# Causal masking of the row-maximum scores moved from a TensorE accumulate to a fused VectorE add-and-reduce

A Trainium2 kernel in raw Bass, reviewed for correctness before it was run.

## The reference

~~~python
import numpy as np
import jax
import jax.numpy as jnp
def _softmax(x, axis=-1):
    return jax.nn.softmax(x, axis=axis)
def _gelu(x):
    return jax.nn.gelu(x, approximate=True)
def _silu(x):
    return jax.nn.silu(x)
def _sigmoid(x):
    return jax.nn.sigmoid(x)
def _layernorm(x, axis=-1, eps=1e-5):
    m = jnp.mean(x, axis=axis, keepdims=True)
    v = jnp.var(x, axis=axis, keepdims=True)
    return (x - m) / jnp.sqrt(v + eps)
def _scatter_add(tgt, idx, src, axis=0):
    return tgt.at[idx].add(src)
def _segment_sum(src, seg, n):
    return jax.ops.segment_sum(src, seg, n)
kernel_name = 'mk_prb_d1_jaxref_1024_081cb2'
def setup_inputs(seed: int = 0):
    np.random.seed(seed)
    _w = jnp.asarray
    def _L0_attn_setup():
        import jax, jax.numpy as jnp
        import numpy as np
        import math
        B, T, C = (2, 2048, 1024)
        H = 16
        D = C // H
        def alibi_slopes(n_heads):
            start = 2.0 ** (-2.0 ** (-(math.log2(n_heads) - 3)))
            return jnp.asarray([start * start ** i for i in range(n_heads)], dtype=jnp.float32)
        key = jax.random.key(seed)
        ks = jax.random.split(key, 6)
        x = jax.random.normal(ks[0], (B, T, C), dtype=jnp.float32)
        W_attn = jax.random.normal(ks[1], (C, 3 * C), dtype=jnp.float32) * 0.02
        b_attn = jnp.zeros((3 * C,), dtype=jnp.float32)
        W_proj = jax.random.normal(ks[2], (C, C), dtype=jnp.float32) * 0.02
        b_proj = jnp.zeros((C,), dtype=jnp.float32)
        temperature = jnp.ones((1,), dtype=jnp.float32) * 2.0
        return {'x': x, 'W_attn': W_attn, 'b_attn': b_attn, 'W_proj': W_proj, 'b_proj': b_proj, 'temperature': temperature}
    _L0_attn_in = _L0_attn_setup()
    def _L0_ffn_setup():
        import jax, jax.numpy as jnp
        import numpy as np
        DIM = 1024
        HIDDEN = 3072
        SCALE = 1.0 / 127.0
        def _dequant(w_int, dtype):
            return w_int.astype(dtype) * jnp.asarray(SCALE, dtype)
        key = jax.random.key(seed)
        k_x, k_g, k_u, k_d = jax.random.split(key, 4)
        x = jax.random.normal(k_x, (4, 2048, DIM), dtype=jnp.float32)
        w_gate = jax.random.randint(k_g, (HIDDEN, DIM), -127, 128, dtype=jnp.int32)
        w_up = jax.random.randint(k_u, (HIDDEN, DIM), -127, 128, dtype=jnp.int32)
        w_down = jax.random.randint(k_d, (DIM, HIDDEN), -127, 128, dtype=jnp.int32)
        return {'x': x, 'w_gate': w_gate, 'w_up': w_up, 'w_down': w_down}
    _L0_ffn_in = _L0_ffn_setup()
    _d = {
        "L0_attn_x": _L0_attn_in["x"],
        "L0_attn_W_attn": _L0_attn_in["W_attn"],
        "L0_attn_b_attn": _L0_attn_in["b_attn"],
        "L0_attn_W_proj": _L0_attn_in["W_proj"],
        "L0_attn_b_proj": _L0_attn_in["b_proj"],
        "L0_attn_temperature": _L0_attn_in["temperature"],
        "L0_ffn_w_gate": _L0_ffn_in["w_gate"],
        "L0_ffn_w_up": _L0_ffn_in["w_up"],
        "L0_ffn_w_down": _L0_ffn_in["w_down"],
    }
    _x0 = _d["L0_attn_x"]
    _d["L0_attn_x"] = jax.random.normal(jax.random.fold_in(jax.random.key(seed), 1), (8, 2048, 1024), dtype=_x0.dtype)
    del _x0
    return _d
def reference(L0_attn_x, L0_attn_W_attn, L0_attn_b_attn, L0_attn_W_proj, L0_attn_b_proj, L0_attn_temperature, L0_ffn_w_gate, L0_ffn_w_up, L0_ffn_w_down):
    def _L0_attn_ref(x, W_attn, b_attn, W_proj, b_proj, temperature):
        import jax, jax.numpy as jnp
        import numpy as np
        import math
        B, T, C = (2, 2048, 1024)
        H = 16
        D = C // H
        def alibi_slopes(n_heads):
            start = 2.0 ** (-2.0 ** (-(math.log2(n_heads) - 3)))
            return jnp.asarray([start * start ** i for i in range(n_heads)], dtype=jnp.float32)
        Bc, Tc, Cc = x.shape
        qkv = x @ W_attn + b_attn
        q, k, v = jnp.split(qkv, 3, axis=-1)
        q = q.reshape(Bc, Tc, H, D)
        k = k.reshape(Bc, Tc, H, D)
        v = v.reshape(Bc, Tc, H, D)
        scale = 1.0 / math.sqrt(D)
        att = jnp.einsum('bqhd,bkhd->bhqk', q, k) * scale
        att = att / temperature
        pos = jnp.arange(Tc, dtype=jnp.float32)
        rel = pos[None, :] - pos[:, None]
        slopes = alibi_slopes(H)
        bias = slopes[:, None, None] * rel[None, :, :]
        causal = pos[None, :] <= pos[:, None]
        bias = jnp.where(causal[None, :, :], bias, -jnp.inf)
        att = att + bias[None, :, :, :]
        w = jax.nn.softmax(att, axis=-1)
        y = jnp.einsum('bhqk,bkhd->bqhd', w, v).reshape(Bc, Tc, Cc)
        return y @ W_proj + b_proj
    def _L0_ffn_ref(x, w_gate, w_up, w_down):
        import jax, jax.numpy as jnp
        import numpy as np
        DIM = 1024
        HIDDEN = 3072
        SCALE = 1.0 / 127.0
        def _dequant(w_int, dtype):
            return w_int.astype(dtype) * jnp.asarray(SCALE, dtype)
        wg = _dequant(w_gate, x.dtype)
        wu = _dequant(w_up, x.dtype)
        wd = _dequant(w_down, x.dtype)
        gate = jnp.einsum('bsd,hd->bsh', x, wg)
        up = jnp.einsum('bsd,hd->bsh', x, wu)
        h = jax.nn.silu(gate) * up
        return jnp.einsum('bsh,dh->bsd', h, wd)
    x = L0_attn_x
    xn = _layernorm(x, axis=-1)
    x = x + _L0_attn_ref(xn, L0_attn_W_attn, L0_attn_b_attn, L0_attn_W_proj, L0_attn_b_proj, L0_attn_temperature) + _L0_ffn_ref(xn, L0_ffn_w_gate, L0_ffn_w_up, L0_ffn_w_down)
    return x
~~~

## The kernel before

This version passed the check below.

Parts that the change does not touch are left out, as marked.

~~~python
import contextlib
import math
import numpy as np
import ml_dtypes
import concourse.bass as bass
import concourse.mybir as mybir
from concourse.bass_utils import run_bass_kernel_spmd
from concourse.alu_op_type import AluOpType
F32 = mybir.dt.float32
BF16 = mybir.dt.bfloat16
I32 = mybir.dt.int32
AF = mybir.ActivationFunctionType
AX = mybir.AxisListType
BF = ml_dtypes.bfloat16
C = 1024
H = 16
HID = 3072
DC = C // 128
HCN = HID // 128
HCP = HCN // 2
NHP = H // 2
KS = 67
KT = 104
VW = 65
NPT = 8
LEAD = 24
NF_ATT = 88
SEMS = (
# ... lines 29 to 32 left out
    "g_set", "g_sel", "g_th", "g_s", "g_xr",
    "v_t", "v_cbq", "v_ln", "v_xn", "v_q", "v_mx", "v_mc", "v_m", "v_rc", "v_y", "v_h", "v_out",
    "a_c", "a_sd", "a_xe", "a_v", "a_k", "a_e", "a_th", "a_g", "a_b",
    "p_c", "p_xT", "p_v", "p_qk", "p_s", "p_m", "p_t", "p_av", "p_g", "p_u", "p_b", "p_d", "p_dl",
)
def score_groups():
# ... lines 39 to 59 left out
def attention_plan(sg, tg):
# ... lines 61 to 72 left out
    while n_yt < 4 * NHP:
        k = len(steps)
        S, T, A, M = [], None, [], None
        goal = LEAD + t * len(sg) / len(tg)
        ready = t < len(tg) and m_at.get(tg[t][0], k) + 2 <= k
        while s < len(sg) and len(S) < 2 and (s + 1 <= goal or not (ready or S)):
            S.append(s)
            scum += sw[s]
# ... lines 81 to 84 left out
        if ready:
            T = t
# ... lines 87 to 95 left out
                if (n // 4) % 2:
                    y_at[n] = k + 3
                    todo_y.append(n)
            a += 1
        if qk_half:
            M = ("qk", qk, 1)
            qk, qk_half = qk + 1, 0
            misc_free = k + 2
        elif k >= misc_free:
            if todo_m and (scum >= m_from[todo_m[0]][0] or s == len(sg)) and k >= m_from[todo_m[0]][1]:
                n = todo_m.pop(0)
                m_at[n] = k
                M = ("m", n, 0)
                misc_free = k + 2
            elif qk < 8 * (NHP - 1) and scum >= 68 * (qk // 8) + 24 + 5 * (qk % 8):
                M = ("qk", qk, 0)
                qk_half = 1
            elif todo_y and k >= y_at[todo_y[0]]:
                n = todo_y.pop(0)
                M = ("yt", n, 0)
                n_yt += 1
        steps.append((S, T, A, M))
    return steps
def gate_up_plan(sg, tg, steps):
    ls = {g[0]: s for s, g in enumerate(sg)}
    lt = {g[0]: t for t, g in enumerate(tg)}
    def op(width):
        return 350 + 2.5 * width
    lack = []
    ended = []
    for S, t, A, M in steps:
        pe = dve = 0
        for s in S:
            n, _, c0, w, _ = sg[s]
            pe += w + (128 if c0 == n % 4 * 512 else 0)
            dve += op(w)
            if ls[n] == s:
                dve += (3 if n % 4 else 2) * op(8)
        if t is not None:
            n, pieces = tg[t]
            for kt, _, _, w in pieces:
                pe += w + (128 if kt >= 4 * (n % 4) else 0)
        for a in A:
            pe += sum(4 - x[1] for x in tg[a][1]) * 72
        dve += len(ended) * (op(4) + op(256))
        ended = [a for a in A if lt[tg[a][0]] == a]
        if M is not None and M[0] == "m":
            pe += 128
            dve += op(512)
        elif M is not None and M[0] == "qk":
            pe += 4 * 512
            if M[2] and M[1] % 2 == 0:
                dve += op(512) + 300
        lack.append(dve - pe)
    lack = [sum(lack[max(0, k - 2):k + 3]) / len(lack[max(0, k - 2):k + 3]) for k in range(len(lack))]
    total = NF_ATT * 16 * 512
    lo, hi = -10000.0, 10000.0
    for _ in range(60):
        mid = (lo + hi) / 2
        if sum(max(0.0, x + mid) for x in lack) < total:
            lo = mid
        else:
            hi = mid
    done, out = 0.0, []
    for x in lack:
        done += (max(0.0, x + hi) + total / len(lack)) / 2
        out.append(min(NF_ATT * 16, int(done / 512 + 0.5)))
    out[-1] = NF_ATT * 16
    return out
def build_program(T):
    NT = T // 128
    NTB = T // 512
    nc = bass.Bass("TRN2", target_bir_lowering=False)
    def din(name, shape, dt):
        return nc.dram_tensor(name, shape, dt, kind="ExternalInput").ap()
    xin = din("xin", [T, C], F32)
    wqk_r = din("wqk_r", [NHP, 128, 2048], F32)
    wv_r = din("wv_r", [2, 128, DC * 512], F32)
    battn_qk = din("battn_qk", [128, 16], F32)
    battn_v = din("battn_v", [128, DC], F32)
    wproj_r = din("wproj_r", [128, DC * C], F32)
    bproj = din("bproj", [1, C], F32)
    temp = din("temp", [1, 1], F32)
    wg_r = din("wg_r", [HCP, 128, 2048], I32)
    wu_r = din("wu_r", [HCP, 128, 2048], I32)
    wd_r = din("wd_r", [HCP, 128, 2048], I32)
    ident = din("ident", [128, 128], BF16)
    masks = din("masks", [128, 256], BF16)
    tiles = din("tiles", [8, 512], BF16)
    slopes = din("slopes", [H, 3, T], BF16)
    ones_f = din("ones_f", [1, 128], F32)
    out_d = nc.dram_tensor("out", [T, C], F32, kind="ExternalOutput").ap()
    h_sc = nc.dram_tensor("h_sc", [NTB, 128, HCN * 512], BF16, kind="Internal").ap()
    wd_sc = nc.dram_tensor("wd_sc", [HCP, 128, 2048], BF16, kind="Internal").ap()
    st = contextlib.ExitStack()
    with st:
        E = st.enter_context
        sem = {s: E(nc.semaphore(s)) for s in SEMS}
        def sb(stack, name, shape, dt):
            return stack.enter_context(nc.sbuf_tensor(name, shape, dt))
        ident_s = sb(st, "ident_s", [128, 128], BF16)
        mask_s = sb(st, "mask_s", [128, 256], BF16)
        tile_s = sb(st, "tile_s", [128, 512], BF16)
        onesf_s = sb(st, "onesf_s", [1, 128], F32)
        bqk_s = sb(st, "bqk_s", [128, 16], F32)
        bv_b = sb(st, "bv_b", [128, DC], BF16)
        temp_s = sb(st, "temp_s", [1, 1], F32)
        t8_s = sb(st, "t8_s", [1, 1], F32)
        c11_s = sb(st, "c11_s", [1, 1], F32)
        eps_s = sb(st, "eps_s", [128, 1], F32)
        cvec_s = sb(st, "cvec_s", [128, 1], F32)
        cbq_s = sb(st, "cbq_s", [128, 8], F32)
        nm = [sb(st, f"nm{i}", [128, KT], BF16) for i in range(2)]
        with contextlib.ExitStack() as s6:
            hb1 = sb(s6, "hb1", [128, HCN * 512], BF16)
        xnT = sb(st, "xnT", [128, DC * T], BF16)
        wgbuf = [sb(st, f"wgbuf{i}", [128, 2048], BF16) for i in range(2)]
        wubuf = [sb(st, f"wubuf{i}", [128, 2048], BF16) for i in range(2)]
        wpj_b = sb(st, "wpj_b", [128, DC * C], BF16)
        with contextlib.ExitStack() as s0:
            xstage = [sb(s0, f"xstage{i}", [128, C], F32) for i in range(4)]
            wv_b = sb(s0, "wv_b", [128, DC * C], BF16)
        YT = sb(st, "YT", [128, NHP * T], BF16)
        with contextlib.ExitStack() as s1:
            Vt = sb(s1, "Vt", [128, NT * H * VW], BF16)
            with contextlib.ExitStack() as s2:
                xn_st = [sb(s2, f"xn_st{i}", [128, C], BF16) for i in range(4)]
                st6 = [sb(s2, f"st6_{i}", [128, 12], F32) for i in range(4)]
                mv = [sb(s2, f"mv{i}", [128, 2], F32) for i in range(4)]
                sd = [sb(s2, f"sd{i}", [128, 1], F32) for i in range(4)]
                rs = [sb(s2, f"rs{i}", [128, 1], F32) for i in range(4)]
            pt = [sb(s1, f"pt{i}", [128, 512], BF16) for i in range(NPT)]
            ysb = [sb(s1, f"ysb{i}", [128, 512], BF16) for i in range(4)]
            gs_s = [sb(s1, f"gs_s{i}", [128, 512], BF16) for i in range(2)]
            th_s = [sb(s1, f"th_s{i}", [128, 512], F32) for i in range(2)]
            gh_s = [sb(s1, f"gh_s{i}", [128, 512], BF16) for i in range(2)]
            hst = [sb(s1, f"hst{i}", [128, 512], BF16) for i in range(4)]
            cm = sb(s1, "cm", [128, 32], F32)
            nmf = sb(s1, "nmf", [128, 8], F32)
            rc = sb(s1, "rc", [128, 8], F32)
# ... lines 236 to 250 left out
        with contextlib.ExitStack() as s4:
            ps_s = s4.enter_context(nc.psum_tensor("ps_s", [128, 1024], F32))
            ps_t = s4.enter_context(nc.psum_tensor("ps_t", [128, 1024], F32))
            ps_y = s4.enter_context(nc.psum_tensor("ps_y", [128, 512], F32))
            ps_m = s4.enter_context(nc.psum_tensor("ps_m", [128, 512], F32))
            ps_gu = s4.enter_context(nc.psum_tensor("ps_gu", [128, 1024], F32))
        with contextlib.ExitStack() as s5:
            ps_dn = s5.enter_context(nc.psum_tensor("ps_dn", [128, 2048], F32))
# ... lines 259 to 262 left out
        NU = 4 * H
# ... lines 264 to 266 left out
        NF = NTB * HCN
        CL = [sum(len(cleared(g)) for g in tg[:t + 1]) for t in range(len(tg))]
# ... lines 269 to 275 left out
        FM = gate_up_plan(sg, tg, steps)
        hb = [hb0, hb1]
        qk_free = [4] + [FM[k] // 16 + 1 for k, x in enumerate(steps) if x[3] is not None and x[3][0] == "qk"
                         and x[3][1] % 8 == 7 and x[3][2]]
        xT3 = xnT.rearrange("p (d t) -> p d t", d=DC)
# ... lines 281 to 284 left out
        for _, _, _, M in steps:
            if M is None:
                continue
            if M[0] == "m":
# ... lines 289 to 302 left out
        def _(e):
# ... lines 304 to 329 left out
            for tc in range(NTB):
                shift(0, tc, False)
                shift(0, tc, True)
            for k, (_, t, _, M) in enumerate(steps):
                if M is not None and M[0] == "qk" and M[2]:
                    p, u = M[1] // 8 + 1, M[1] % 8
                    if u == 0:
# ... lines 337 to 339 left out
                    shift(p, u // 2, u % 2)
                if M is not None and M[0] == "yt":
                    n = M[1]
                    p, b = n // 8, n % 4
# ... lines 344 to 379 left out
        def _(e):
# ... lines 381 to 408 left out
            def silu(f):
                e.wait_ge(sem["a_th"], f + 1)
                e.tensor_scalar(th_s[f % 2][:, :], th_s[f % 2][:, :], 1.0, 1.0, AluOpType.add,
                                AluOpType.mult).then_inc(sem["g_th"], 1)
                e.wait_ge(sem["g_th"], f + 1)
                e.wait_ge(sem["a_g"], f + 1)
                if f >= 2:
                    e.wait_ge(sem["v_h"], f - 1)
                e.tensor_tensor(gs_s[f % 2][:, :], th_s[f % 2][:, :], gh_s[f % 2][:, :],
                                AluOpType.mult).then_inc(sem["g_s"], 1)
            def gate_and_loads(f):
                silu(f)
# ... lines 421 to 435 left out
            for k, (_, t, _, _) in enumerate(steps):
                if t is not None and cleared(tg[t]):
                    e.wait_ge(sem["a_e"], t + 1)
                    for _, _, off, _ in cleared(tg[t]):
                        e.affine_select(pt[t % NPT][:, off:off + 128], pt[t % NPT][:, off:off + 128], [[1, 128]],
                                        AluOpType.is_ge, 0.0, base=0, channel_multiplier=-1).then_inc(
                                            sem["g_sel"], 1)
                for f in units_ended(k, 7):
# ... lines 444 to 450 left out
            for tt in range(NT):
# ... lines 452 to 457 left out
                e.wait_ge(sem[f"l_xr{tt % 2}"], 16 * (tt // 2 + 1))
                e.tensor_tensor(xres[tt % 2][:, :], xres[tt % 2][:, :], bias_b[:, :], AluOpType.add).then_inc(
                    sem["g_xr"], 1)
        @block.vector
        def _(e):
            def evac_q(p, tc):
# ... lines 464 to 466 left out
                e.tensor_scalar(qst[:, tc * 512:(tc + 1) * 512], ps_m[:, :], cvec_s[:, :],
                                cbq_s[:, p:p + 1], AluOpType.mult, AluOpType.add).then_inc(sem["v_q"], 1)
            def gate_times_up(f):
                e.wait_ge(sem["g_s"], f + 1)
# ... lines 471 to 475 left out
                e.scalar_tensor_tensor(hst[f % 4][:, :], ps_gu[:, 512:1024], 1.0 / 127.0, gs_s[f % 2][:, :],
                                       AluOpType.mult, AluOpType.mult).then_inc(sem["v_h"], 1)
            e.memset(eps_s[:, :], 1e-5)
            e.memset(nm[0][:, :], 0.0)
            e.memset(nm[1][:, :], 0.0).then_inc(sem["v_t"], 1)
            for i in range(NT + 1):
# ... lines 482 to 489 left out
                if i:
# ... lines 491 to 496 left out
                    e.tensor_scalar(xn_st[b][:, :], xstage[b][:, :], mv[b][:, 0:1], rs[b][:, :],
                                    AluOpType.subtract, AluOpType.mult).then_inc(sem["v_xn"], 1)
                if i == 1:
                    e.wait_ge(sem["l_const"], 16 * 5)
                    e.tensor_scalar(t8_s[0:1, :], temp_s[0:1, :], 8.0, None, AluOpType.mult).then_inc(
                        sem["v_t"], 1)
                    e.wait_ge(sem["v_t"], 2)
                    e.reciprocal(c11_s[0:1, :], t8_s[0:1, :]).then_inc(sem["v_t"], 1)
                if i == 5:
                    e.wait_ge(sem["a_c"], 1)
                    e.tensor_scalar(cbq_s[:, :], bqk_s[:, 0:8], cvec_s[:, :], None, AluOpType.mult).then_inc(
                        sem["v_cbq"], 1)
                    e.wait_ge(sem["v_cbq"], 1)
                if i >= 6 and i % 4 == 2:
                    evac_q(0, i // 4 - 1)
            evac_q(0, NTB - 1)
            y_due = []
            n_qk = 4
            for k, (S, _, A, M) in enumerate(steps):
                for n in y_due:
                    b, j, par = n % 4, (n // 4) % 2, n % 2
                    p = n // 8
                    y3 = ps_y[:, 0:4 * VW].rearrange("p (i d) -> p i d", d=VW)
                    e.wait_ge(sem["p_av"], T0[n + 1])
                    e.reciprocal(rc[:, par * 4:par * 4 + 4].unsqueeze(2), y3[:, :, 64:65]).then_inc(
                        sem["v_rc"], 1)
                    e.wait_ge(sem["v_rc"], n + 1)
                    if p and j == 0:
                        e.wait_ge(sem[f"l_yt{b}"], 16 * p)
                    e.scalar_tensor_tensor(
                        ysb[b].rearrange("p (i d) -> p i d", d=128)[:, :, j * 64:j * 64 + 64],
                        y3[:, :, 0:64], 127.0,
                        rc[:, par * 4:par * 4 + 4].unsqueeze(2).broadcast_to([128, 4, 64]),
                        AluOpType.mult, AluOpType.mult).then_inc(sem["v_y"], 1)
                y_due = [tg[a][0] for a in A if T0[tg[a][0] + 1] == a + 1]
                for s in S:
                    n, i, _, w, part = sg[s]
                    b, par = n % 4, n % 2
                    c0 = par * 16 + 4 * i + part
                    e.wait_ge(sem["p_s"], s + 1)
                    e.tensor_reduce(cm[:, c0:c0 + 1], ps_s[:, s % 2 * 512:s % 2 * 512 + w], AX.X,
                                    AluOpType.max, negate=True).then_inc(sem["v_mx"], 1)
                    if S0[n + 1] == s + 1:
                        c3 = cm[:, par * 16:par * 16 + 16].rearrange("p (i c) -> p i c", c=4)
                        f3 = nmf[:, par * 4:par * 4 + 4].unsqueeze(2)
                        n3 = nm[par][:, 96:KT].rearrange("p (i c) -> p i c", c=2)
                        c = MC0[n]
                        e.wait_ge(sem["v_mx"], s + 1)
                        if n == 0:
                            e.wait_ge(sem["v_t"], 1)
                        if b:
                            e.tensor_reduce(f3, c3[:, :, 0:b + 1], AX.X, AluOpType.min).then_inc(
                                sem["v_mc"], 1)
                            src = f3
                            c += 1
                            e.wait_ge(sem["v_mc"], c)
                        else:
                            src = c3[:, :, 0:1]
                        if n >= 2:
                            e.wait_ge(sem["p_m"], n - 1)
                        e.tensor_copy(n3[:, :, 0:1], src).then_inc(sem["v_mc"], 1)
                        e.wait_ge(sem["v_mc"], c + 1)
                        e.tensor_tensor(n3[:, :, 1:2], src, n3[:, :, 0:1], AluOpType.subtract).then_inc(
                            sem["v_mc"], 1)
                if M is not None and M[0] == "qk" and M[2] and M[1] % 2 == 0:
                    evac_q(M[1] // 8 + 1, M[1] % 8 // 2)
                if M is not None and M[0] == "m":
                    n = M[1]
                    h, b = n // 4, n % 4
                    e.wait_ge(sem["p_m"], n + 1)
                    e.tensor_tensor(
                        qx[h // 2 % 2][h % 2][96:KT, b * 512:(b + 1) * 512].rearrange("p (i q) -> p i q", i=4),
                        ps_m[96:KT, 0:128].unsqueeze(1).broadcast_to([8, 4, 128]),
                        tile_s[96:KT, :].rearrange("p (i q) -> p i q", i=4), AluOpType.mult).then_inc(
                            sem["v_m"], 1)
                for f in units_ended(k, 15):
# ... lines 573 to 575 left out
            for tt in range(NT):
# ... lines 577 to 579 left out
                for half in range(2):
# ... lines 581 to 585 left out
                    e.scalar_tensor_tensor(outsb[tt % 2][:, half * 512:(half + 1) * 512],
                                           ps_dn[:, bk * 512:(bk + 1) * 512], 1.0 / 127.0,
                                           xres[tt % 2][:, half * 512:(half + 1) * 512],
                                           AluOpType.mult, AluOpType.add).then_inc(sem["v_out"], 1)
        @block.scalar
        def _(e):
# ... lines 592 to 597 left out
            def tanh_gate(f):
# ... lines 599 to 603 left out
                e.activation(gh_s[f % 2][:, :], ps_gu[:, 0:512], AF.Copy, scale=0.5 / 127.0).then_inc(
                    sem["a_g"], 1)
            e.dma_start(out=ident_s[:, :], in_=ident[:, :]).then_inc(sem["l_id"], 16)
            for dst, src in ((onesf_s[:, :], ones_f[:, :]), (temp_s[:, :], temp[:, :]),
                             (bqk_s[:, :], battn_qk[:, :]), (mask_s[:, :], masks[:, :]),
                             (tile_s[96:KT, :], tiles[:, :])):
                e.dma_start(out=dst, in_=src).then_inc(sem["l_const"], 16)
            e.wait_ge(sem["v_t"], 1)
            V3 = Vt.rearrange("p (g d) -> p g d", d=VW)
            for i in range(NT + 3):
# ... lines 614 to 620 left out
                if 2 <= i < NT + 2:
                    k = i - 2
                    e.wait_ge(sem["p_xT"], k + 1)
                    e.activation(xT3[:, :, k * 128:(k + 1) * 128],
                                 (ps_gu if k % 2 else ps_s).rearrange("p (d t) -> p d t", d=DC),
                                 AF.Copy).then_inc(sem["a_xe"], 1)
                for x, (tt, half) in enumerate(v_at.get(i - 2, [])):
# ... lines 628 to 631 left out
                    e.activation(V3[:, tt * H + half * 8:tt * H + half * 8 + 8, 0:64],
                                 ps_t[:, n % 2 * 512:n % 2 * 512 + 512].rearrange("p (g d) -> p g d", d=64),
                                 AF.Copy).then_inc(sem["a_v"], 1)
                    if i == 6 and x == 0:
# ... lines 636 to 639 left out
            for k, (_, t, _, M) in enumerate(steps):
                if t is not None:
                    n, pieces = tg[t]
                    w = sum(x[3] for x in pieces)
                    e.wait_ge(sem["p_t"], t + 1)
                    if t >= NPT:
                        e.wait_ge(sem["p_av"], t - NPT + 1)
                    e.activation(pt[t % NPT][:, 0:w], ps_t[:, t % 2 * 512:t % 2 * 512 + w], AF.Exp).then_inc(
                        sem["a_e"], 1)
                for f in units_ended(k, 7):
                    tanh_gate(f)
                if M is None:
                    continue
                if M[0] == "qk" and M[2] and M[1] % 2:
# ... lines 654 to 675 left out
        def _(e):
            def q_or_k(p, u, ps, dcs):
                f0 = (u % 2) * 128
                tc = u // 2
                for dc in dcs:
                    mm = e.matmul(ps[:, :], wqk_b[p % 2][:, f0 + dc * 256:f0 + dc * 256 + 128],
                                  xnT[:, dc * T + tc * 512:dc * T + (tc + 1) * 512],
                                  start=(dc == 0), stop=(dc == DC - 1))
                return mm
            def gate_up(m0, m1):
                for m in range(m0, m1):
# ... lines 687 to 696 left out
                    w0 = hc % 2 * 1024 + dc * 128
                    mm = e.matmul(ps_gu[:, r // 8 * 512:r // 8 * 512 + 512], w[:, w0:w0 + 128],
                                  xnT[:, dc * T + tb * 512:dc * T + tb * 512 + 512],
                                  start=(dc == 0), stop=(dc == DC - 1))
                    if r == 7:
                        mm.then_inc(sem["p_g"], 1)
                    if r == 15:
                        mm.then_inc(sem["p_u"], 1)
            e.wait_ge(sem["l_id"], 16)
            for i in range(NT + 2):
                if i < NT:
# ... lines 708 to 710 left out
                    for dc in range(DC):
                        mm = e.matmul((ps_gu if i % 2 else ps_s)[:, dc * 128:dc * 128 + 128],
                                      xn_st[i % 4][:, dc * 128:(dc + 1) * 128], ident_s[:, :],
                                      start=(dc % 4 == 0), stop=(dc % 4 == 3))
                    mm.then_inc(sem["p_xT"], 1)
                if i == 3:
                    e.wait_ge(sem["v_t"], 3)
                    e.wait_ge(sem["l_const"], 16 * 5)
                    e.matmul(ps_m[:, 0:1], onesf_s[0:1, :], c11_s[0:1, :], start=True, stop=True).then_inc(
                        sem["p_c"], 1)
                for x, (tt, half) in enumerate(v_at.get(i, [])):
# ... lines 722 to 734 left out
                    for dc in range(DC):
                        mm = e.matmul(ps_t[:, n % 2 * 512:n % 2 * 512 + 512],
                                      xnT[:, dc * T + tt * 128:dc * T + (tt + 1) * 128],
                                      wv_b[:, half * 4096 + dc * 512:half * 4096 + dc * 512 + 512],
                                      start=(dc == 0), stop=(dc == DC - 1))
                    mm.then_inc(sem["p_v"], 1)
                if i >= 9 and i % 4 == 1:
                    tc = i // 4 - 1
                    e.wait_ge(sem["v_q"], tc)
                    e.wait_ge(sem["a_k"], tc)
                    q_or_k(0, 2 * tc, ps_m, range(DC)).then_inc(sem["p_qk"], 1)
                    q_or_k(0, 2 * tc + 1, ps_y, range(DC)).then_inc(sem["p_qk"], 1)
            e.wait_ge(sem["v_q"], NTB)
            e.wait_ge(sem["a_k"], NTB)
            e.wait_ge(sem["a_v"], 2 * NT)
            e.wait_ge(sem["g_set"], 13)
            n_m = 0
            for k, (S, t, A, M) in enumerate(steps):
                m0 = FM[k - 1] if k else 0
                mid = m0 + (FM[k] - m0 + 1) // 2
                if t is not None:
                    n, pieces = tg[t]
                    h, b = n // 4, n % 4
                    q_, k_ = qx[h // 2 % 2][h % 2], kx[h // 2 % 2][h % 2]
                    c0 = t % 2 * 512
                    if t >= 2:
                        e.wait_ge(sem["a_e"], t - 1)
                    if T0[n] == t:
                        e.wait_ge(sem["v_m"], n + 1)
                    for x, (kt, i0, off, w) in enumerate(pieces):
                        last = x == len(pieces) - 1
                        diag = kt >= 4 * b and not cleared(tg[t])
                        mm = e.matmul(ps_t[:, c0 + off:c0 + off + w], k_[0:KT, kt * 128:(kt + 1) * 128],
                                      q_[0:KT, b * 512 + i0 * 128:(b + 1) * 512],
                                      start=(x == 0), stop=(last and not diag))
                        if diag:
                            mm = e.matmul(ps_t[:, c0 + off:c0 + off + 128], ident_s[:, :], mask_s[:, 128:256],
                                          start=False, stop=last)
                    mm.then_inc(sem["p_t"], 1)
                gate_up(m0, mid)
                for s in S:
                    n, i, c0, w, _ = sg[s]
                    h, b = n // 4, n % 4
                    par = h // 2 % 2
                    q_, k_ = qx[par][h % 2], kx[par][h % 2]
                    r0 = s % 2 * 512
                    if s >= 2:
                        e.wait_ge(sem["v_mx"], s - 1)
                    if S0[n] == s and h % 2 == 0:
                        e.wait_ge(sem[f"l_h{par}{b}"], (96 if b == 0 else 64) * (h // 4 + 1))
                    diag = c0 == b * 512
                    mm = e.matmul(ps_s[:, r0:r0 + w], q_[0:KS, b * 512 + i * 128:b * 512 + (i + 1) * 128],
                                  k_[0:KS, c0:c0 + w], start=True, stop=not diag)
                    if diag:
                        mm = e.matmul(ps_s[:, r0 + w - 128:r0 + w], ident_s[:, :], mask_s[:, 0:128],
                                      start=False, stop=True)
                    mm.then_inc(sem["p_s"], 1)
                gate_up(mid, FM[k])
                for a in A:
                    n, pieces = tg[a]
                    h = n // 4
                    if cleared(tg[a]):
                        e.wait_ge(sem["g_sel"], CL[a])
                    else:
                        e.wait_ge(sem["a_e"], a + 1)
                    if T0[n] == a and n:
                        e.wait_ge(sem["v_y"], n)
                    for x, (kt, i0, off, w) in enumerate(pieces):
                        for i in range(i0, 4):
                            c0 = off + (i - i0) * 128
                            mm = e.matmul(ps_y[:, i * VW:(i + 1) * VW], pt[a % NPT][:, c0:c0 + 128],
                                          Vt[:, (kt * H + h) * VW:(kt * H + h + 1) * VW],
                                          start=(T0[n] == a and x == 0 and i == i0),
                                          stop=(T0[n + 1] == a + 1 and i == 3))
                    mm.then_inc(sem["p_av"], 1)
                if M is None or M[0] == "yt":
                    continue
                if not (M[0] == "qk" and M[2]):
                    e.wait_ge(sem[m_free(n_m)[0]], m_free(n_m)[1])
                if M[0] == "m":
                    n = M[1]
                    e.wait_ge(sem["v_mc"], MC0[n + 1])
                    e.matmul(ps_m[0:KT, 0:128], nm[n % 2][:, :], ident_s[:, :], start=True,
                             stop=True).then_inc(sem["p_m"], 1)
                    n_m += 1
                elif M[2] == 0:
                    if M[1] % 8 == 0:
                        p = M[1] // 8 + 1
                        e.wait_ge(sem[f"l_wq{p % 2}"], 16 * (p // 2 + 1))
                    q_or_k(M[1] // 8 + 1, M[1] % 8, ps_m, range(0, 4))
                else:
# ... lines 826 to 833 left out
            for half in range(2):
                ps = ps_m if half else ps_y
                for cc in range(DC):
                    e.matmul(ps[:, :], bv_b[:, cc:cc + 1].broadcast_to([128, 128]),
                             wpj_b[:, cc * C + half * 512:cc * C + half * 512 + 512], start=(cc == 0),
                             stop=False)
                e.matmul(ps[:, :], onesf_s[0:1, :], bpj_f[0:1, half * 512:half * 512 + 512], start=False,
                         stop=True).then_inc(sem["p_b"], 1)
            e.wait_ge(sem["v_mx"], len(sg))
            e.wait_ge(sem["a_e"], len(tg))
            def out_part(tt, kind, half, last):
                tb, ts = divmod(tt, 4)
                r0 = tt % 2 * 1024 + half * 512
                if kind < DC:
                    return e.matmul(ps_dn[:, r0:r0 + 512],
                                    YT[:, kind * T + tt * 128:kind * T + (tt + 1) * 128],
                                    wpj_b[:, kind * C + half * 512:kind * C + half * 512 + 512],
                                    start=(kind == 0), stop=False)
                hc = kind - DC
                return e.matmul(ps_dn[:, r0:r0 + 512],
                                hb[tb % 2][:, hc * 512 + ts * 128:hc * 512 + ts * 128 + 128],
                                wdres[:, hc * 1024 + half * 512:hc * 1024 + half * 512 + 512],
                                start=False, stop=last)
            for tt in range(NT):
                tb, ts = divmod(tt, 4)
                if tt >= 2:
                    e.wait_ge(sem["v_out"], 2 * (tt - 1))
                if tt == NT - 1:
                    for kind in range(DC + HCN):
                        mm = out_part(tt, kind, 0, kind == DC + HCN - 1)
                    mm.then_inc(sem["p_dl"], 1)
                    for kind in range(DC + HCN):
                        mm = out_part(tt, kind, 1, kind == DC + HCN - 1)
                    mm.then_inc(sem["p_d"], 1)
                    continue
                for kind in range(DC + HCN):
                    if kind == DC and tt == 0:
                        e.wait_ge(sem["l_wd"], 16 * HCP)
                    if kind == DC and ts == 0:
                        e.wait_ge(sem[f"l_hb{tb % 2}"], 16 * (tb // 2 + 1))
                    for half in range(2):
                        mm = out_part(tt, kind, half, kind == DC + HCN - 1)
                mm.then_inc(sem["p_d"], 1)
    return nc
def _consts(T):
    start = 2.0 ** (-(2.0 ** -(math.log2(H) - 3)))
    slopes = np.array([start * start ** i for i in range(H)], dtype=np.float32)
    rest = slopes.astype(np.float64)[:, None] * np.arange(T, dtype=np.float64)[None, :]
    parts = []
    for _ in range(3):
        parts.append(rest.astype(np.float32).astype(BF))
        rest = rest - parts[-1].astype(np.float64)
    tiles = np.repeat(np.repeat(np.eye(4, dtype=np.float32), 2, axis=0), 128, axis=1)
    i = np.arange(128)
    masks = np.zeros((128, 256), dtype=np.float32)
    masks[:, 0:128][i[None, :] > i[:, None]] = -1e38
    masks[:, 128:256][i[:, None] > i[None, :]] = -1e38
    return {
        "ident": np.eye(128, dtype=BF),
        "masks": masks.astype(BF),
        "tiles": tiles.astype(BF),
        "slopes": np.ascontiguousarray(np.stack(parts, axis=1)),
        "ones_f": np.ones((1, 128), dtype=np.float32),
    }
def make_inputs(xb, W_attn, b_attn, W_proj, b_proj, temperature, wg, wu, wd, T):
    con = _consts(T)
    wgr = np.ascontiguousarray(
        wg.reshape(HCP, 2, 128, DC, 128).transpose(0, 4, 1, 3, 2).reshape(HCP, 128, 2048))
    wur = np.ascontiguousarray(
        wu.reshape(HCP, 2, 128, DC, 128).transpose(0, 4, 1, 3, 2).reshape(HCP, 128, 2048))
    wdr = np.ascontiguousarray(
        wd.T.reshape(HCP, 2, 128, C).transpose(0, 2, 1, 3).reshape(HCP, 128, 2048))
    wqk = W_attn[:, :2 * C].reshape(DC, 128, 2, NHP, 128).transpose(3, 1, 0, 2, 4).reshape(NHP, 128, 2048)
    d = {
        "xin": np.ascontiguousarray(xb),
        "wqk_r": np.ascontiguousarray(wqk),
        "wv_r": np.ascontiguousarray(
            W_attn[:, 2 * C:].reshape(DC, 128, 2, 512).transpose(2, 1, 0, 3).reshape(2, 128, DC * 512)),
        "battn_qk": np.ascontiguousarray(b_attn[:2048].reshape(16, 128).T),
        "battn_v": np.ascontiguousarray(b_attn[2048:].reshape(DC, 128).T),
        "wproj_r": np.ascontiguousarray(W_proj.reshape(DC, 128, C).transpose(1, 0, 2).reshape(128, DC * C)),
        "bproj": np.ascontiguousarray(b_proj.reshape(1, C)),
        "temp": np.ascontiguousarray(temperature.reshape(1, 1)),
        "wg_r": wgr,
        "wu_r": wur,
        "wd_r": wdr,
    }
    d.update(con)
    return d
def kernel(L0_attn_x, L0_attn_W_attn, L0_attn_b_attn, L0_attn_W_proj,
           L0_attn_b_proj, L0_attn_temperature, L0_ffn_w_gate, L0_ffn_w_up,
           L0_ffn_w_down):
    T = int(L0_attn_x.shape[1])
    x = np.ascontiguousarray(np.asarray(L0_attn_x, dtype=np.float32))
    W_attn = np.asarray(L0_attn_W_attn, dtype=np.float32)
    b_attn = np.asarray(L0_attn_b_attn, dtype=np.float32)
    W_proj = np.asarray(L0_attn_W_proj, dtype=np.float32)
    b_proj = np.asarray(L0_attn_b_proj, dtype=np.float32)
    tempv = np.asarray(L0_attn_temperature, dtype=np.float32)
    wg = np.asarray(L0_ffn_w_gate, dtype=np.int32)
    wu = np.asarray(L0_ffn_w_up, dtype=np.int32)
    wd = np.asarray(L0_ffn_w_down, dtype=np.int32)
    nc = build_program(T)
    in_maps = [make_inputs(x[b], W_attn, b_attn, W_proj, b_proj, tempv, wg, wu, wd, T)
# ... lines 938 to 941 left out
~~~

## The change

The score pass that finds each query row's maximum used a second 128-column matmul per diagonal group to add the causal mask in PSUM. This version drops that matmul and lets VectorE add the mask while it reduces, through `tensor_tensor_reduce` with scale -1 and a min, so the negated maximum still lands in `cm`. The mask constant grows to 640 columns so that one slice of width `w` puts the triangle on the last 128 columns. The TensorE cost estimate used for gate/up interleaving is lowered to match.

~~~diff
--- before.py
+++ after.py
@@ -126,9 +126,9 @@
     for S, t, A, M in steps:
         pe = dve = 0
         for s in S:
             n, _, c0, w, _ = sg[s]
-            pe += w + (128 if c0 == n % 4 * 512 else 0)
+            pe += w
             dve += op(w)
             if ls[n] == s:
                 dve += (3 if n % 4 else 2) * op(8)
         if t is not None:
@@ -179,9 +179,9 @@
     wg_r = din("wg_r", [HCP, 128, 2048], I32)
     wu_r = din("wu_r", [HCP, 128, 2048], I32)
     wd_r = din("wd_r", [HCP, 128, 2048], I32)
     ident = din("ident", [128, 128], BF16)
-    masks = din("masks", [128, 256], BF16)
+    masks = din("masks", [128, 640], BF16)
     tiles = din("tiles", [8, 512], BF16)
     slopes = din("slopes", [H, 3, T], BF16)
     ones_f = din("ones_f", [1, 128], F32)
     out_d = nc.dram_tensor("out", [T, C], F32, kind="ExternalOutput").ap()
@@ -193,9 +193,10 @@
         sem = {s: E(nc.semaphore(s)) for s in SEMS}
         def sb(stack, name, shape, dt):
             return stack.enter_context(nc.sbuf_tensor(name, shape, dt))
         ident_s = sb(st, "ident_s", [128, 128], BF16)
-        mask_s = sb(st, "mask_s", [128, 256], BF16)
+        mask_s = sb(st, "mask_s", [128, 640], BF16)
+        mscr = sb(st, "mscr", [128, 512], BF16)
         tile_s = sb(st, "tile_s", [128, 512], BF16)
         onesf_s = sb(st, "onesf_s", [1, 128], F32)
         bqk_s = sb(st, "bqk_s", [128, 16], F32)
         bv_b = sb(st, "bv_b", [128, DC], BF16)
@@ -533,10 +534,15 @@
                     n, i, _, w, part = sg[s]
                     b, par = n % 4, n % 2
                     c0 = par * 16 + 4 * i + part
                     e.wait_ge(sem["p_s"], s + 1)
-                    e.tensor_reduce(cm[:, c0:c0 + 1], ps_s[:, s % 2 * 512:s % 2 * 512 + w], AX.X,
-                                    AluOpType.max, negate=True).then_inc(sem["v_mx"], 1)
+                    if part == b:
+                        e.tensor_tensor_reduce(mscr[:, 0:w], ps_s[:, s % 2 * 512:s % 2 * 512 + w],
+                                               mask_s[:, 640 - w:640], -1.0, 3.0e38, AluOpType.add,
+                                               AluOpType.min, cm[:, c0:c0 + 1]).then_inc(sem["v_mx"], 1)
+                    else:
+                        e.tensor_reduce(cm[:, c0:c0 + 1], ps_s[:, s % 2 * 512:s % 2 * 512 + w], AX.X,
+                                        AluOpType.max, negate=True).then_inc(sem["v_mx"], 1)
                     if S0[n + 1] == s + 1:
                         c3 = cm[:, par * 16:par * 16 + 16].rearrange("p (i c) -> p i c", c=4)
                         f3 = nmf[:, par * 4:par * 4 + 4].unsqueeze(2)
                         n3 = nm[par][:, 96:KT].rearrange("p (i c) -> p i c", c=2)
@@ -767,9 +773,9 @@
                         mm = e.matmul(ps_t[:, c0 + off:c0 + off + w], k_[0:KT, kt * 128:(kt + 1) * 128],
                                       q_[0:KT, b * 512 + i0 * 128:(b + 1) * 512],
                                       start=(x == 0), stop=(last and not diag))
                         if diag:
-                            mm = e.matmul(ps_t[:, c0 + off:c0 + off + 128], ident_s[:, :], mask_s[:, 128:256],
+                            mm = e.matmul(ps_t[:, c0 + off:c0 + off + 128], ident_s[:, :], mask_s[:, 0:128],
                                           start=False, stop=last)
                     mm.then_inc(sem["p_t"], 1)
                 gate_up(m0, mid)
                 for s in S:
@@ -781,15 +787,10 @@
                     if s >= 2:
                         e.wait_ge(sem["v_mx"], s - 1)
                     if S0[n] == s and h % 2 == 0:
                         e.wait_ge(sem[f"l_h{par}{b}"], (96 if b == 0 else 64) * (h // 4 + 1))
-                    diag = c0 == b * 512
-                    mm = e.matmul(ps_s[:, r0:r0 + w], q_[0:KS, b * 512 + i * 128:b * 512 + (i + 1) * 128],
-                                  k_[0:KS, c0:c0 + w], start=True, stop=not diag)
-                    if diag:
-                        mm = e.matmul(ps_s[:, r0 + w - 128:r0 + w], ident_s[:, :], mask_s[:, 0:128],
-                                      start=False, stop=True)
-                    mm.then_inc(sem["p_s"], 1)
+                    e.matmul(ps_s[:, r0:r0 + w], q_[0:KS, b * 512 + i * 128:b * 512 + (i + 1) * 128],
+                             k_[0:KS, c0:c0 + w], start=True, stop=True).then_inc(sem["p_s"], 1)
                 gate_up(mid, FM[k])
                 for a in A:
                     n, pieces = tg[a]
                     h = n // 4
@@ -873,8 +874,9 @@
                         e.wait_ge(sem[f"l_hb{tb % 2}"], 16 * (tb // 2 + 1))
                     for half in range(2):
                         mm = out_part(tt, kind, half, kind == DC + HCN - 1)
                 mm.then_inc(sem["p_d"], 1)
+    mybir.codegen_inst_isa_subclasses(nc)
     return nc
 def _consts(T):
     start = 2.0 ** (-(2.0 ** -(math.log2(H) - 3)))
     slopes = np.array([start * start ** i for i in range(H)], dtype=np.float32)
@@ -884,11 +886,11 @@
         parts.append(rest.astype(np.float32).astype(BF))
         rest = rest - parts[-1].astype(np.float64)
     tiles = np.repeat(np.repeat(np.eye(4, dtype=np.float32), 2, axis=0), 128, axis=1)
     i = np.arange(128)
-    masks = np.zeros((128, 256), dtype=np.float32)
-    masks[:, 0:128][i[None, :] > i[:, None]] = -1e38
-    masks[:, 128:256][i[:, None] > i[None, :]] = -1e38
+    masks = np.zeros((128, 640), dtype=np.float32)
+    masks[:, 0:128][i[:, None] > i[None, :]] = -1e38
+    masks[:, 512:640][i[None, :] > i[:, None]] = -1e38
     return {
         "ident": np.eye(128, dtype=BF),
         "masks": masks.astype(BF),
         "tiles": tiles.astype(BF),
~~~

## The check

The check is the build for the chip, then a run in the instruction-level simulator with its race detector on. The run must end, and the outputs must be finite and agree with the reference within bounds. The ways it can end:

A. it passes
B. a data race: two accesses to the same memory (SBUF, PSUM or DRAM) that nothing orders, a PSUM bank conflict among them
C. a semaphore race: a wait that different increments can meet, or an increment or clear that is not ordered with a wait and can change what the wait sees
D. deadlock or hang: instructions wait on each other for ever, whether the build finds the cycle, the simulator stops, or the run times out
E. NaN or inf turns up in an output or on the way
F. wrong values: finite, but they differ from the reference by more than the check allows
G. a read of memory that was never written or still holds another tile's data, or an access out of bounds
H. the build refuses the kernel: no space, an operand or instruction that the hardware rules do not allow, or a check of the builder such as low-precision accumulation
I. the chip stops the program with an error

## The review, before the run

**Mask layout.** `masks[:, 512:640]` is -1e38 where the column exceeds the row, with zeros in 128:512. The slice `mask_s[:, 640 - w:640]` starts at 128 or later for `w` up to 512. Its last 128 columns are the triangle, which is where the old matmul wrote (`r0 + w - 128:r0 + w`). The transposed triangle moves from 128:256 to 0:128, and the `ps_t` matmul now reads `mask_s[:, 0:128]`. Safe.

**Selecting diagonal groups.** The old test was `c0 == b * 512` and the new one is `part == b`. The final min reads `c3[:, :, 0:b + 1]`, so parts run 0..b. With 512-wide parts in key order the two tests agree. `score_groups` is not shown, so this is inferred.

**Arithmetic.** The old result was -max(s + mask). The new one is min over -(s + mask), starting at 3.0e38. Masked entries become about +1e38 and lose to the unmasked diagonal entry. Both 3.0e38 and 1e38 are finite in fp32, and 1e38 is finite in bf16. The accumulator goes to fp32 `cm`. A slight rounding of the maximum would cancel in the softmax.

**Mask load.** VectorE waits `l_const` for `16 * 5` at `i == 1`, which covers all five constant loads including the wider mask. Safe.

**PSUM.** `ps_s` alternates banks by `s % 2`. PE waits `v_mx >= s - 1` before writing bank `s % 2`, and DVE waits `p_s >= s + 1`. Each group still makes exactly one `p_s` and one `v_mx` increment. With a single matmul, `start=True, stop=True` is right. DVE takes one PSUM input and one SBUF input, which is allowed.

**`cm`.** It is read after `wait_ge(v_mx, s + 1)`. Its reuse two blocks later follows the `v_mc` waits. Safe.

**Plan change.** `FM` shifts because `pe` falls by 128 per diagonal group. A deadlock would need one step to finish unit f's up half and start unit f+1's up half, since DVE handles unit f only after that step's reductions and evacuation. That spans ten matmuls. The plan averages 1408 matmuls over at least 320 steps, at most 4.4 per step. The smoothing and the half-uniform blend should keep peaks near 6 to 8. `qk_free` is recomputed from `FM`.

**Space.** The change adds 768 B of mask and 1024 B of `mscr` per partition. The visible tiles plus plausible sizes for the hidden `qx`, `kx`, `qst` and `wqk_b` come close to 205 KiB. The Trainium skill's SBUF page gives about 208 KiB usable. This is tight but probably fits. Both additions sit in the base region, so later overlays all shift by the same amount.

**Build.** `tensor_tensor_reduce` is new here, and `mybir.codegen_inst_isa_subclasses(nc)` is added after the block, apparently to encode it. Argument order (scale, initial value, op0, op1, accumulator) is consistent with the intended formula. The op1 is a min, so a low-precision accumulation check should not object to the bf16 `mscr`.

**Least trusted place: `mscr`.** Every diagonal reduction writes the same `mscr[:, 0:w]`. Reduction s is ordered after s-2 through `p_s` and PE's `v_mx` wait, but nothing waits for s-1. For `b == 0` every group is diagonal, so consecutive instructions overwrite one buffer with only VectorE program order between them.

Nobody reads `mscr`, so this is pure same-engine write-after-write. The Trainium skill's VectorE page warns about read-after-write without a semaphore and does not report in-order writes overtaking each other. A strict detector could still flag it. The kernel elsewhere waits even before overwriting its own memset (`if n == 0: e.wait_ge(sem["v_t"], 1)`). Indexing a second buffer by `s % 2` would close the question.

The balance favours a pass, with the `mscr` overwrite as the main threat.

A 0.56, B 0.24, C 0.01, D 0.03, E 0.02, F 0.03, G 0.01, H 0.09, I 0.01

Forecast: A

## The result

The version failed with a data race.

~~~text
RaceCondition: Single-core race (core 0)
WRITE(mscr) without proper synchronization with prior op WRITE(mscr) which is DVE instruction #91, but this WRITE is only synchronized with DVE instructions through #90.
Prior Instruction I-1911 : DVE TENSOR_TENSOR_REDUCE_ADD_MIN out=[dt.bfloat16@mscr_set:[[512, 128], [1, 128]], dt.float32@cm_set:[[32, 128], [1, 1]]] in=[dt.float32@ps_s_set:[[1024, 128], [1, 128]], dt.bfloat16@mask_s_set+512:[[640, 128], [1, 128]], 300000000000000000000000000000000000000, -1] isa_opcode=174 verify=True op_name=TENSOR_TENSOR_REDUCE_ADD_MIN rd1_en=True subdim=0 shape=CustomDveShape.TTSS imm2=0.0 row=1 perf_max=0 stateful=False 
Current Instruction I-1913 : DVE TENSOR_TENSOR_REDUCE_ADD_MIN out=[dt.bfloat16@mscr_set:[[512, 128], [1, 256]], dt.float32@cm_set+4:[[32, 128], [1, 1]]] in=[dt.float32@ps_s_set+512:[[1024, 128], [1, 256]], dt.bfloat16@mask_s_set+384:[[640, 128], [1, 256]], 300000000000000000000000000000000000000, -1] isa_opcode=174 verify=True op_name=TENSOR_TENSOR_REDUCE_ADD_MIN rd1_en=True subdim=0 shape=CustomDveShape.TTSS imm2=0.0 row=1 perf_max=0 stateful=False 
~~~

## The repair

A later version passed the same check. Against the failing version:

~~~diff
--- before.py
+++ after.py
@@ -189,19 +189,18 @@
     wd_sc = nc.dram_tensor("wd_sc", [HCP, 128, 2048], BF16, kind="Internal").ap()
     st = contextlib.ExitStack()
     with st:
         E = st.enter_context
         sem = {s: E(nc.semaphore(s)) for s in SEMS}
         def sb(stack, name, shape, dt):
             return stack.enter_context(nc.sbuf_tensor(name, shape, dt))
         ident_s = sb(st, "ident_s", [128, 128], BF16)
         mask_s = sb(st, "mask_s", [128, 640], BF16)
-        mscr = sb(st, "mscr", [128, 512], BF16)
         tile_s = sb(st, "tile_s", [128, 512], BF16)
         onesf_s = sb(st, "onesf_s", [1, 128], F32)
         bqk_s = sb(st, "bqk_s", [128, 16], F32)
         bv_b = sb(st, "bv_b", [128, DC], BF16)
         temp_s = sb(st, "temp_s", [1, 1], F32)
         t8_s = sb(st, "t8_s", [1, 1], F32)
         c11_s = sb(st, "c11_s", [1, 1], F32)
         eps_s = sb(st, "eps_s", [128, 1], F32)
         cvec_s = sb(st, "cvec_s", [128, 1], F32)
@@ -530,19 +529,20 @@
                         rc[:, par * 4:par * 4 + 4].unsqueeze(2).broadcast_to([128, 4, 64]),
                         AluOpType.mult, AluOpType.mult).then_inc(sem["v_y"], 1)
                 y_due = [tg[a][0] for a in A if T0[tg[a][0] + 1] == a + 1]
                 for s in S:
                     n, i, _, w, part = sg[s]
                     b, par = n % 4, n % 2
                     c0 = par * 16 + 4 * i + part
                     e.wait_ge(sem["p_s"], s + 1)
                     if part == b:
-                        e.tensor_tensor_reduce(mscr[:, 0:w], ps_s[:, s % 2 * 512:s % 2 * 512 + w],
+                        e.tensor_tensor_reduce(ps_s[:, s % 2 * 512:s % 2 * 512 + w],
+                                               ps_s[:, s % 2 * 512:s % 2 * 512 + w],
                                                mask_s[:, 640 - w:640], -1.0, 3.0e38, AluOpType.add,
                                                AluOpType.min, cm[:, c0:c0 + 1]).then_inc(sem["v_mx"], 1)
                     else:
                         e.tensor_reduce(cm[:, c0:c0 + 1], ps_s[:, s % 2 * 512:s % 2 * 512 + w], AX.X,
                                         AluOpType.max, negate=True).then_inc(sem["v_mx"], 1)
                     if S0[n + 1] == s + 1:
                         c3 = cm[:, par * 16:par * 16 + 16].rearrange("p (i c) -> p i c", c=4)
                         f3 = nmf[:, par * 4:par * 4 + 4].unsqueeze(2)
                         n3 = nm[par][:, 96:KT].rearrange("p (i c) -> p i c", c=2)
~~~

## Which parts matter

Each of these was run through the same check:

- only the part of the repair at lines 539 to 539 (from `e.tensor_tensor_reduce(mscr[:, 0:w], ps_s[:, s % 2 * 512:s % 2 * 512 +`) of the failing version: passed the check

## Why

The fault is the scratch output of the new reduction. Every diagonal score group runs `e.tensor_tensor_reduce(mscr[:, 0:w], ...)`, and all of them share the one buffer `mscr`, starting at column 0. Within a block, no wait is placed to order one such write after the write of the group just before it. In the code shown, VectorE waits for its own `v_mx` count only after the last reduction of a block.

**What does order the reductions.** Before reduction `s`, VectorE waits `e.wait_ge(sem["p_s"], s + 1)`, which PE signals from score matmul `s`. Before that matmul PE waits, `if s >= 2`, for `e.wait_ge(sem["v_mx"], s - 1)`. That count shows that reductions 0 to `s - 2` are complete and says nothing about `s - 1`. This is enough for `ps_s`, which has two halves picked by `s % 2`. It is one short for `mscr`, which has a single copy.

**How the message fits.** The two operand lists place the pair. The earlier instruction, for a group of width 128, writes one column of `cm_set` at offset 0, and the later one, for a group of width 256, writes one column at `cm_set+4`. With `c0 = par * 16 + 4 * i + part`, offset 0 is `i = 0`, `part = 0`, and offset 4 is `i = 1`, `part = 0`, both with `par = 0`. The fused branch needs `part == b`, so `b = 0` and `n` is a multiple of 4.

The `ps_s` offsets 0 and 512 are the two halves, as for an even `s` and the next one. The masks at 512 and 384 are `640 - w` for the two widths. These are therefore neighbouring query tiles of one `b = 0` block. The earlier write is DVE #91, and the later one is ordered only through #90, one instruction short.

The operands alone do not say which `n` this is. The first block is likely, since PE waits `e.wait_ge(sem["v_q"], NTB)` before the steps, and that covers the last `evac_q` just ahead of the step loop.

The version before did not have this problem. Its `tensor_reduce` wrote only `cm`, where neighbouring groups use different columns.

**The repair.** The line that matters replaces the output `mscr[:, 0:w]` with `ps_s[:, s % 2 * 512:s % 2 * 512 + w]`. The discarded elementwise result then lands in the group's own score half.

- Reductions `s - 1` and `s` now write different halves.
- While groups remain, the next user of the same half is matmul `s + 2`, which waits `v_mx >= s + 1`, so reduction `s` is complete. Reduction `s + 2` then follows through `p_s`.
- Nothing else in the visible code reads that half after the reduction, and matmul `s + 2` has `start=True`, so every column that reduction `s + 2` reads has been freshly overwritten.
- The output is fp32, which meets the 4-byte rule for VectorE writes to PSUM.

This removes the unordered overwrite rather than hiding it, because the existing two-slot handshake now covers every byte of the elementwise output. The part run confirms it: the change at line 539 alone passed. Deleting the `mscr` declaration only frees 1024 bytes per partition and has nothing to do with the race.

Two other cures look sufficient but were not run: a second scratch buffer chosen by `s % 2`, or a wait on `v_mx >= s` before the fused reduction.

The evidence does not settle whether groups with `b > 0` would also have been reported. The order of groups comes from `score_groups`, whose lines are left out, and the output printed holds a single report.

## On a chip

Probably only the checker objects: the visible code never reads `mscr`, and the values that are used go to separate columns of `cm`, so the order of the two scratch writes cannot change an output. This rests on the code; the Trainium skill's VectorE page measures stale same-engine reads after writes but says nothing of two writes in this position, and nothing was run on a chip.

## The review in hindsight

The review found the exact fault and then chose another letter. It wrote "Reduction s is ordered after s-2 through `p_s` and PE's `v_mx` wait, but nothing waits for s-1", which is what the tool's #90 against #91 says. It also named `b == 0` as the place, and the repair works on the `s % 2` principle it proposed.

What went wrong is the weight given to a true remark, "Nobody reads `mscr`, so this is pure same-engine write-after-write", and to the next one, that the skill page does not report in-order writes overtaking each other. That argues about harm on the chip. The check asks whether anything orders the two accesses, and a missing reader does not answer that.

It noted that "A strict detector could still flag it" but still leaned towards program order on VectorE counting as order. The code shown suggested otherwise. The review itself quoted `if n == 0: e.wait_ge(sem["v_t"], 1)`, a wait before VectorE overwrites part of `nm`, which VectorE itself had cleared with `memset`. The code also waits after its own VectorE results with `e.wait_ge(sem["v_rc"], n + 1)` and `e.wait_ge(sem["v_mc"], c + 1)`. A kernel that passed with such waits makes a report of an unguarded overwrite the likelier outcome, so B should have stood above A.

Its conclusions on the mask layout, the fp32 range, the interleaving plan, space and the build were not contradicted: the failing version built and reached the simulator, and the part run, which changed line 539 alone and kept the `mscr` declaration, passed.

## What to carry to other kernels

When a fused instruction gains a throwaway output, treat that output as a real buffer and ask what orders each write to it after the previous one, even on one engine and even if nobody reads it. Count how far back the existing semaphores reach: a two-slot handshake orders step `s` after `s - 2`, so by itself it does not protect a buffer with a single slot. Writing the throwaway result into a slot that the handshake already guards can remove the race without a new semaphore; check that nothing still reads that slot and that its memory accepts the output's dtype.
